# A change to a kernel

A Trainium2 kernel in Tile. Each change is traced through the code before it is run; then its result is given, and at the end why.

## The inputs

From the reference program:

~~~python
kernel_name = 'mk_gnn_preln_d2_gnn_r8_15b216'
~~~

The reference program's inputs, by name, type and shape:

~~~text
x: float32 [12500, 128]
src: int32 [400000]
dst: int32 [400000]
edge_attr_64: float32 [400000, 64]
edge_type_8: int32 [400000]
edge_weight1: float32 [400000, 1]
L0_gnn_We1: float32 [320, 32]
L0_gnn_be1: float32 [32]
L0_gnn_We2: float32 [32, 128]
L0_gnn_be2: float32 [128]
L0_gnn_Wn1: float32 [256, 64]
L0_gnn_bn1: float32 [64]
L0_gnn_Wn2: float32 [64, 128]
L0_gnn_bn2: float32 [128]
L1_gnn_W: float32 [8, 128, 128]
L1_gnn_b: float32 [8, 128]
~~~

## The kernel

This version passes the check below.

~~~python
from contextlib import ExitStack
import concourse.bass as bass
import concourse.tile as tile
from concourse import mybir
from concourse.bass import ds
from concourse._compat import with_exitstack
F32 = mybir.dt.float32
F32R = mybir.dt.float32r
BF16 = mybir.dt.bfloat16
I32 = mybir.dt.int32
AF = mybir.ActivationFunctionType
OP = mybir.AluOpType
AX = mybir.AxisListType
ENG = mybir.EngineType
PSUM = bass.MemoryType.PSUM
DRAM = bass.MemoryType.DRAM
P = 128
D = 128
DE = 64
R = 8
N = 12500
E = 400000
EPS = 1e-5
NJ = -(-N // P)
NP = P * NJ
GJ = 7
CT = 8
CE = CT * P
SC = 3
ST = SC * CT
NT = -(-E // P)
NC = -(-E // CE)
NS = -(-NC // SC)
NSP = NS + NS % 2
NCP = NSP * SC
NTP = NCP * CT
CR = next(i for i in range(P, 0, -1) if NCP % i == 0)
CQ = NCP // CR
WB = 42
WR = 3 * WB
T0 = 12 * CT
NONE = 16384
@with_exitstack
def gnn_kernel(
    ctx: ExitStack,
    tc: tile.TileContext,
    x: bass.AP,
    src: bass.AP,
    dst_t: bass.AP,
    et: bass.AP,
    ew: bass.AP,
    dst_c: bass.AP,
    dst_s: bass.AP,
    ea: bass.AP,
    we1: bass.AP,
    be1: bass.AP,
    we2: bass.AP,
    be2: bass.AP,
    wn1: bass.AP,
    bn1: bass.AP,
    wn2: bass.AP,
    bn2: bass.AP,
    w: bass.AP,
    b: bass.AP,
    eye: bass.AP,
    iota: bass.AP,
    nodes: bass.AP,
    out: bass.AP,
):
    nc = tc.nc
    block = nc.cur_bb
    queues = {}
    def traced():
        return len(block.bb.instructions)
    def in_order(start, *engines):
        for i in block.bb.instructions[start:]:
            if i.engine in engines:
                if i.engine in queues:
                    tc.add_manual_dep(
                        i, queues[i.engine].name,
                        mybir.DependencyInfo(mybir.DependencyClass.NoSync,
                                             mybir.DependencyReason.DATA), reason="in order")
                queues[i.engine] = i
    start = traced()
    const = ctx.enter_context(tc.tile_pool(name="const", bufs=1))
    dram = ctx.enter_context(tc.tile_pool(name="dram", bufs=1, space=DRAM))
    tab_a = dram.tile([NP, 32], F32, name="tab_a")
    tab_cb = dram.tile([NP * 3, 96], BF16, name="tab_cb")
    agg0_d = dram.tile([NP + P, D], F32, name="agg0_d")
    x1_d = dram.tile([NP + P, D], F32, name="x1_d")
    agg_d = dram.tile([NP + P, D], F32, name="agg_d")
    tab_h = dram.tile([NP + P, R * D], F32, name="tab_h")
    rel_d = dram.tile([NCP, CE], BF16, name="rel_d")
    ends_d = dram.tile([2, NCP], F32, name="ends_d")
    span_d = dram.tile([1, NSP], F32, name="span_d")
    ident = const.tile([P, P], F32, name="ident")
    w_node = const.tile([P, P], F32, name="w_node")
    eps_t = const.tile([P, 1], F32, name="eps_t")
    nc.vector.memset(eps_t, EPS)
    src0 = const.tile([P, T0], I32, name="src0")
    src_sb = const.tile([P, NTP], I32, name="src_sb")
    iota_f = const.tile([P, P], F32, name="iota_f")
    nid = const.tile([WR, 1], F32, name="nid")
    nid_b = const.tile([WR, CE], BF16, name="nid_b")
    w_ea = const.tile([P, 64], F32, name="w_ea")
    w_e2 = const.tile([P, 4, D], F32, name="w_e2")
    w_msg = const.tile([P, 64], F32, name="w_msg")
    w_n2 = const.tile([P, 2 * D], F32, name="w_n2")
    b_e1 = const.tile([P, 1], F32, name="b_e1")
    b_e2 = const.tile([P, 1], F32, name="b_e2")
    b_n1 = const.tile([P, 1], F32, name="b_n1")
    b_n2 = const.tile([P, D], F32, name="b_n2")
    w_f = const.tile([P, R * D], F32, name="w_f")
    b_f = const.tile([P, R * D], F32, name="b_f")
    ew_sb = const.tile([P, NTP], F32, name="ew_sb")
    hidx_sb = const.tile([P, NTP], I32, name="hidx_sb")
    rel_t = const.tile([P, NTP], F32, name="rel_t")
    rel_s = const.tile([P, NTP], F32, name="rel_s")
    cidx = const.tile([1, NCP], I32, name="cidx")
    span = const.tile([1, NSP], I32, name="span")
    reach = const.tile([1, NSP], I32, name="reach")
    bad = const.tile([1, 1], I32, name="bad")
    base = const.tile([P, NSP], F32, name="base")
    gpool = ctx.enter_context(tc.tile_pool(name="gather", bufs=1))
    x_g = x[0:NP, :].rearrange("(p j) d -> p j d", j=NJ)
    a_g = tab_a.rearrange("(p j) d -> p j d", j=NJ)
    cb_g = tab_cb.rearrange("(p j q) d -> p j (q d)", j=NJ, q=3)
    groups, g = [], 0
    while g < NJ:
        n = min(GJ if g else 4, NJ - g)
        groups.append((g, n))
        g += n
    def zero(zeros, table):
        rows = table.rearrange("(p j) d -> p j d", p=P)
        for g in range(0, NJ + 1, 4):
            n = min(4, NJ + 1 - g)
            nc.sync.dma_start(rows[:, g:g + n, :], zeros[:, :n, :])
            yield
    kept = tc.tile_pool(name="n0k", bufs=1)
    keep = kept.__enter__()
    with tc.tile_pool(name="n0", bufs=2) as pool, \
            tc.tile_pool(name="n0_ps", bufs=4, space=PSUM) as psum:
        warm = pool.tile([P, 1], F32, name="warm")
        nc.scalar.activation(warm, eps_t, AF.Sqrt)
        xs = []
        for i, (g, n) in enumerate(groups):
            xg = pool.tile([P, GJ, D], F32, name="xg", bufs=7)
            nc.sync.dma_start(xg[:, :n, :], x_g[:, g:g + n, :])
            xs.append(xg)
            if i == 0:
                nc.scalar.dma_start(ident, eye)
                nc.scalar.dma_start(w_node[:, 0:32], we1[0:D, :])
                nc.scalar.dma_start(w_node[:, 32:96], wn1[0:D, :])
                nc.scalar.dma_start(w_node[:, 96:128], we1[D:2 * D, :])
        nc.sync.dma_start(src0, src[:, 0:T0])
        acbs, xms, quads = [], [], []
        DVE_CENTRES = (0, len(groups) - 2, len(groups) - 1)
        def products():
            i, q, m, hT = quads.pop(0)
            (acb, rs), (g, n) = acbs[i], groups[i]
            pn = psum.tile([P, 4, P], F32, name="pn")
            for j in range(m):
                nc.tensor.matmul(pn[:, j, :], hT[:, j, :], w_node, start=True, stop=True)
            if i > len(groups) // 2 and q % 8:
                nc.vector.tensor_copy(acb[:, q:q + m, :], pn[:, :m, :])
            else:
                nc.scalar.copy(acb[:, q:q + m, :], pn[:, :m, :])
            if q + m == n:
                at = pool.tile([P, GJ, 32], F32, name="at")
                nc.vector.tensor_tensor(at[:, :n, :], acb[:, :, 0:32],
                                        rs[:, :, None].to_broadcast([P, n, 32]), op=OP.mult)
                nc.sync.dma_start(a_g[:, g:g + n, :], at[:, :n, :])
        def turned(i):
            n = groups[i][1]
            for q in range(0, n, 4):
                m = min(4, n - q)
                pt = psum.tile([P, 4, P], F32, name="pt")
                for j in range(m):
                    nc.tensor.transpose(pt[:, j, :], xms[i][:, q + j, :], ident)
                hT = pool.tile([P, 4, P], F32, name="hT", bufs=4)
                nc.scalar.activation(hT[:, :m, :], pt[:, :m, :], AF.Relu)
                quads.append((i, q, m, hT))
                if len(quads) > 2:
                    products()
        for i, (xg, (g, n)) in enumerate(zip(xs, groups)):
            if i % 4 == 0:
                g0 = g
                st = pool.tile([P, 4 * GJ, 6], F32, name="st")
                rs = keep.tile([P, 4 * GJ], F32, name=f"rs{g}")
            k = g - g0
            for j in range(n):
                nc.vector.bn_stats(st[:, k + j, :], xg[:, j, :])
            mean = pool.tile([P, GJ], F32, name="mean", bufs=4)
            nc.vector.tensor_add(mean[:, :n], st[:, k:k + n, 1], st[:, k:k + n, 4])
            nc.vector.tensor_scalar(mean[:, :n], mean[:, :n], 0.5, None, op0=OP.mult)
            xm = pool.tile([P, GJ, D], F32, name="xm", bufs=6)
            eng = nc.vector if i in DVE_CENTRES else nc.gpsimd
            eng.tensor_tensor(xm[:, :n, :], xg[:, :n, :],
                              mean[:, :n, None].to_broadcast([P, n, D]), op=OP.subtract)
            if i % 4 == 3 or i == len(groups) - 1:
                m = k + n
                dm = pool.tile([P, 4 * GJ], F32, name="dm")
                nc.vector.tensor_sub(dm[:, :m], st[:, :m, 1], st[:, :m, 4])
                var = pool.tile([P, 4 * GJ], F32, name="var")
                nc.vector.tensor_add(var[:, :m], st[:, :m, 2], st[:, :m, 5])
                sq = pool.tile([P, 4 * GJ], F32, name="sq")
                nc.vector.scalar_tensor_tensor(sq[:, :m], dm[:, :m], 0.25 * D, dm[:, :m],
                                               op0=OP.mult, op1=OP.mult)
                nc.vector.tensor_add(var[:, :m], var[:, :m], sq[:, :m])
                sd = pool.tile([P, 4 * GJ], F32, name="sd")
                nc.scalar.activation(sd[:, :m], var[:, :m], AF.Sqrt, bias=eps_t, scale=1.0 / D)
                nc.vector.reciprocal(rs[:, :m], sd[:, :m])
            acb = keep.tile([P, n, P], F32, name=f"acb{g}")
            acbs.append((acb, rs[:, k:k + n]))
            xms.append(xm)
            if i >= 3:
                turned(i - 3)
        for i in range(max(0, len(groups) - 3), len(groups)):
            turned(i)
        while quads:
            products()
    with tc.tile_pool(name="n1", bufs=2) as pool:
        nc.scalar.dma_start(iota_f, iota)
        nc.scalar.dma_start(nid, nodes)
        nc.vector.tensor_copy(nid_b, nid.to_broadcast([WR, CE]))
        nc.vector.memset(w_ea, 0.0)
        nc.vector.memset(w_e2, 0.0)
        nc.vector.memset(w_n2, 0.0)
        for i in range(2):
            nc.scalar.dma_start(w_ea[64 * i:64 * i + 64, 32 * i:32 * i + 32],
                                we1[2 * D:2 * D + DE, :])
            nc.scalar.dma_start(w_n2[64 * i:64 * i + 64, D * i:D * i + D], wn2)
            nc.scalar.dma_start(b_n1[64 * i:64 * i + 64, :], bn1)
        for i in range(4):
            nc.scalar.dma_start(w_e2[32 * i:32 * i + 32, i, :], we2)
            nc.scalar.dma_start(b_e1[32 * i:32 * i + 32, :], be1)
        nc.scalar.dma_start(w_msg, wn1[D:2 * D, :])
        nc.scalar.dma_start(b_e2, be2)
        nc.scalar.dma_start(b_n2, bn2.to_broadcast([P, D]))
        rows = pool.tile([CR, CQ, CE], I32, name="rows", bufs=1)
        nc.sync.dma_start(rows, dst_c.rearrange("(s c) e -> s c e", c=CQ))
        lo = pool.tile([CR, CQ], F32, name="lo", bufs=1)
        hi = pool.tile([CR, CQ], F32, name="hi", bufs=1)
        nc.vector.tensor_reduce(lo, rows, AX.X, OP.min)
        nc.sync.dma_start(ends_d[0:1, :].rearrange("o (s c) -> (o s) c", c=CQ), lo)
        rel = pool.tile([CR, CQ, CE], BF16, name="rel", bufs=1)
        nc.vector.tensor_sub(rel, rows, lo[:, :, None].to_broadcast([CR, CQ, CE]))
        nc.sync.dma_start(rel_d.rearrange("(s c) e -> s c e", c=CQ), rel)
        nc.vector.scalar_tensor_tensor(rows, rows, float(N), rows, op0=OP.is_lt, op1=OP.mult)
        nc.vector.tensor_reduce(hi, rows, AX.X, OP.max)
        nc.sync.dma_start(ends_d[1:2, :].rearrange("o (s c) -> (o s) c", c=CQ), hi)
        nc.sync.dma_start(src_sb, src)
        def split(i):
            (acb, rs), (g, n) = acbs[i], groups[i]
            cb = pool.tile([P, GJ, 96], F32, name="cb", bufs=3)
            nc.vector.tensor_tensor(cb[:, :n, :], acb[:, :, 32:128],
                                    rs[:, :, None].to_broadcast([P, n, 96]), op=OP.mult)
            cs = pool.tile([P, GJ, 3, 96], BF16, name="cs", bufs=3)
            nc.scalar.copy(cs[:, :n, 0, :], cb[:, :n, :])
            nc.vector.tensor_sub(cb[:, :n, :], cb[:, :n, :], cs[:, :n, 0, :])
            nc.scalar.copy(cs[:, :n, 1, :], cb[:, :n, :])
            nc.vector.tensor_sub(cs[:, :n, 2, :], cb[:, :n, :], cs[:, :n, 1, :])
            nc.sync.dma_start(cb_g[:, g:g + n, :],
                              cs[:, :n, :, :].rearrange("p j q d -> p j (q d)"))
        half = len(groups) // 2
        for i in range(half):
            split(i)
        los = pool.tile([1, NCP], F32, name="los", bufs=1)
        his = pool.tile([1, NCP], F32, name="his", bufs=1)
        nc.sync.dma_start(los, ends_d[0:1, :])
        nc.sync.dma_start(his, ends_d[1:2, :])
        slo = pool.tile([1, NSP], F32, name="slo", bufs=1)
        shi = pool.tile([1, NSP], F32, name="shi", bufs=1)
        nc.vector.tensor_scalar(cidx, los, 3.0, None, op0=OP.mult)
        nc.vector.tensor_reduce(slo, los.rearrange("o (s c) -> o s c", c=SC), AX.X, OP.min)
        nc.vector.tensor_reduce(shi, his.rearrange("o (s c) -> o s c", c=SC), AX.X, OP.max)
        nc.vector.tensor_copy(span, slo)
        nc.sync.dma_start(span_d, slo)
        nc.sync.dma_start(rel_s.bitcast(I32), dst_s)
        for i in range(half, len(groups) - 1):
            split(i)
        nc.sync.dma_start(base, span_d.to_broadcast([P, NSP]))
        nc.vector.tensor_sub(rel_s.rearrange("p (s t) -> p s t", t=ST),
                             rel_s.bitcast(I32).rearrange("p (s t) -> p s t", t=ST),
                             base[:, :, None].to_broadcast([P, NSP, ST]))
        split(len(groups) - 1)
        v1 = pool.tile([1, NCP], F32, name="v1", bufs=1)
        vs = pool.tile([1, 5], F32, name="vs", bufs=1)
        nc.vector.scalar_tensor_tensor(v1, his, 1.0 - WB, los, op0=OP.add, op1=OP.subtract)
        nc.vector.tensor_reduce(vs[:, 0:1], v1[:, :NC], AX.X, OP.max)
        v2 = pool.tile([1, NSP], F32, name="v2", bufs=1)
        nc.vector.tensor_sub(v2, shi, slo)
        nc.vector.tensor_scalar(reach, v2, 1.0, None, op0=OP.add)
        nc.vector.tensor_scalar(v2, v2, 1.0 - P, None, op0=OP.add)
        nc.vector.tensor_reduce(vs[:, 1:2], v2[:, :NS], AX.X, OP.max)
        v3 = pool.tile([1, NS - 1], F32, name="v3", bufs=1)
        nc.vector.tensor_sub(v3, slo[:, 1:NS], slo[:, :NS - 1])
        nc.vector.tensor_scalar(v3, v3, -float(P), None, op0=OP.add)
        nc.vector.tensor_reduce(vs[:, 2:3], v3, AX.X, OP.max)
        nc.vector.tensor_copy(vs[:, 3:4], slo[:, 0:1])
        nc.vector.tensor_scalar(vs[:, 4:5], slo[:, NS - 1:NS], -1.0, float(N - P),
                                op0=OP.mult, op1=OP.add)
        vm = pool.tile([1, 1], F32, name="vm", bufs=1)
        nc.vector.tensor_reduce(vm, vs, AX.X, OP.max)
        nc.vector.tensor_scalar(bad, vm, 0.0, None, op0=OP.is_gt)
    kept.__exit__(None, None, None)
    in_order(start, ENG.SP)
    def gather_a(idx):
        gb = gpool.tile([P, CT, 32], F32, name="gb", bufs=16)
        for t in range(CT):
            nc.gpsimd.indirect_dma_start(
                out=gb[:, t, :], out_offset=None, in_=tab_a,
                in_offset=bass.IndirectOffsetOnAxis(ap=idx(t), axis=0))
        return gb
    class Edges:
        def __init__(self, pool, psum):
            self.pool, self.psum = pool, psum
        def load(self, c, row):
            self.eat = self.pool.tile([P, 512], F32, name="eat", bufs=5)
            nc.sync.dma_start(self.eat, ea[ds(c, 1), :, :].rearrange("o k e -> (o k) e"))
            self.win = self.pool.tile([WR, 96], BF16, name="win", bufs=8)
            nc.sync.dma_start(self.win, tab_cb[ds(row, WR), :])
        def load_rel(self, c):
            self.relb = self.pool.tile([WR, CE], BF16, name="relb", bufs=4)
            nc.sync.dma_start(self.relb, rel_d[c:c + 1, :].to_broadcast([WR, CE]))
        def ends_T(self):
            self.ohT = self.pool.tile([WR, CE], BF16, name="ohT", bufs=4)
            nc.vector.tensor_tensor(self.ohT, self.relb, nid_b, op=OP.is_equal)
        def ends_T_of(self, c, node):
            dstb = self.pool.tile([WR, CE], I32, name="dstb")
            nc.sync.dma_start(dstb, dst_c[ds(c, 1), :].to_broadcast([WR, CE]))
            self.ohT = self.pool.tile([WR, CE], BF16, name="ohT", bufs=4)
            nc.vector.tensor_scalar(self.ohT, dstb, node, None, op0=OP.is_equal)
        def first(self):
            self.pre = self.psum.tile([P, 256], F32, name="pre")
            for i in range(2):
                nc.tensor.matmul(self.pre[64 * i:64 * i + 64, :], w_ea,
                                 self.eat[:, 256 * i:256 * i + 256], start=True, stop=False)
            for a in range(4):
                nc.tensor.matmul(self.pre[32 * a:32 * a + 32, :], self.win[:, 64:96],
                                 self.ohT[:, 256 * a:256 * a + 256], start=False, stop=True)
        def first_src(self, gb):
            agT = self.pool.tile([P, 256], F32, name="agT", bufs=2)
            nc.vector.transpose(agT, gb.rearrange("p t f -> p (t f)"))
            self.z = self.pool.tile([P, 256], F32, name="z", bufs=2)
            nc.vector.tensor_add(self.z, self.pre, agT)
        def first_end(self):
            self.h1 = self.pool.tile([P, 256], F32, name="h1", bufs=2)
            nc.scalar.activation(self.h1, self.z, AF.Relu, bias=b_e1)
        def second(self):
            self.em = []
            for h in range(2):
                pm = self.psum.tile([P, 512], F32, name=f"pm{h}")
                for i in range(2):
                    a = 2 * h + i
                    nc.tensor.matmul(pm[:, 256 * i:256 * i + 256], w_e2[:, a, :], self.h1,
                                     start=True, stop=True)
                em = self.pool.tile([P, 512], F32, name=f"em{h}", bufs=2)
                nc.scalar.activation(em, pm, AF.Relu, bias=b_e2)
                self.em.append(em)
        def third(self):
            u = self.psum.tile([P, 512], F32, name="u")
            for h in range(2):
                nc.tensor.matmul(u[64 * h:64 * h + 64, :], self.win[:, 0:64],
                                 self.ohT[:, 512 * h:512 * h + 512], start=True, stop=False)
            for h in range(2):
                nc.tensor.matmul(u[64 * h:64 * h + 64, :], w_msg, self.em[h],
                                 start=False, stop=True)
            self.h2 = self.pool.tile([P, 512], F32, name="h2", bufs=2)
            nc.scalar.activation(self.h2, u, AF.Relu, bias=b_n1)
        def fourth(self):
            self.pqs = []
            for k in range(2):
                pq = self.psum.tile([P, 4, D], F32, name=f"pq{k}")
                for i in range(2):
                    nc.tensor.matmul(pq[:, 2 * i:2 * i + 2, :],
                                     self.h2[:, P * (2 * k + i):P * (2 * k + i) + P], w_n2,
                                     start=True, stop=True)
                self.pqs.append(pq)
        def fourth_sum(self):
            self.nm = self.pool.tile([P, CT, 2, D], F32R, name="nm", bufs=2)
            self.vs = []
            for k, pq in enumerate(self.pqs):
                v = self.pool.tile([P, 4, D], F32, name="v", bufs=2)
                nc.vector.tensor_add(v, pq, b_n2[:, None, :].to_broadcast([P, 4, D]))
                nc.scalar.activation(self.nm[:, 4 * k:4 * k + 4, 0, :], v, AF.Relu)
                self.vs.append(v)
        def fourth_end(self):
            for k, v in enumerate(self.vs):
                nm = self.nm[:, 4 * k:4 * k + 4, :, :]
                nc.vector.scalar_tensor_tensor(nm[:, :, 1, :], v, 0.0, nm[:, :, 0, :],
                                               op0=OP.max, op1=OP.subtract)
        def ends(self, rel):
            self.oh = self.pool.tile([P, CT, P], F32R, name="oh", bufs=2)
            nc.vector.tensor_tensor(self.oh, iota_f[:, None, :].to_broadcast([P, CT, P]),
                                    rel[:, :, None].to_broadcast([P, CT, P]), op=OP.is_equal)
        def fifth(self, acc, start, stop):
            for i in range(CT):
                nc.tensor.matmul(acc, self.oh[:, i, :],
                                 self.nm[:, i, :, :].rearrange("p q d -> p (q d)"),
                                 start=(start and i == 0), stop=(stop and i == CT - 1))
    def window0(pool, row, n):
        aw = pool.tile([P, D], F32, name="aw0", bufs=2)
        nc.sync.dma_start(aw[:n, :], agg0_d[ds(row, n), :])
        return aw
    def add0(pool, aw, acc, n):
        a2 = pool.tile([P, D], F32, name="a20", bufs=2)
        nc.vector.tensor_add(a2[:n, :], aw[:n, :], acc[:n, 0:D])
        nc.vector.tensor_add(a2[:n, :], a2[:n, :], acc[:n, D:2 * D])
        return a2
    def deviation(pool, xt):
        st = pool.tile([P, 6], F32, name="st1", bufs=3)
        nc.vector.bn_stats(st, xt)
        mv = pool.tile([P, 2], F32, name="mv1", bufs=3)
        nc.vector.bn_aggr(mv, st)
        sd = pool.tile([P, 1], F32, name="sd1", bufs=3)
        nc.scalar.activation(sd, mv[:, 1:2], AF.Sqrt, bias=eps_t)
        return mv, sd
    def normed(pool, xt, mv, sd):
        rs = pool.tile([P, 1], F32, name="rs1", bufs=3)
        nc.vector.reciprocal(rs, sd)
        t = pool.tile([P, D], F32, name="t1", bufs=3)
        nc.vector.tensor_scalar(t, xt, mv[:, 0:1], rs, op0=OP.subtract, op1=OP.mult)
        return t
    def plus_normed(pool, xt, mv, sd):
        x0 = pool.tile([P, D], F32, name="x0")
        nc.vector.scalar_tensor_tensor(x0, normed(pool, xt, mv, sd), 0.0, xt,
                                       op0=OP.max, op1=OP.add)
        return x0
    def rows_h(pool, psum, row, x0, aw, banks):
        x1 = pool.tile([P, D], F32, name="x1", bufs=2)
        nc.vector.tensor_add(x1, x0, aw)
        nc.sync.dma_start(x1_d[ds(row, P), :], x1)
        nc.sync.dma_start(out[ds(row, P), :], x1)
        mv, sd = deviation(pool, x1)
        yield
        t = normed(pool, x1, mv, sd)
        yield
        pt = psum.tile([P, 512], F32, name=banks[0])
        nc.tensor.transpose(pt[:, 0:P], t, ident)
        hT = pool.tile([P, P], F32, name="hT1", bufs=2)
        nc.scalar.activation(hT, pt[:, 0:P], AF.Relu)
        ht = pool.tile([P, R * D], F32, name="ht1", bufs=2)
        for k in range(2):
            cols = slice(512 * k, 512 * k + 512)
            yield
            ph = psum.tile([P, 512], F32, name=banks[1 + k])
            nc.tensor.matmul(ph, hT, w_f[:, cols], start=True, stop=True)
            yield
            nc.vector.tensor_add(ht[:, cols], ph, b_f[:, cols])
        nc.sync.dma_start(tab_h[ds(row, P), :], ht)
    with tc.tile_pool(name="e0", bufs=2) as pool, \
            tc.tile_pool(name="e0_ps", bufs=1, space=PSUM) as psum:
        start = traced()
        chunks, spans = {}, {}
        active = []
        def node_step():
            if active and next(active[0], "done") == "done":
                active.pop(0)
        def load(c):
            e = Edges(pool, psum)
            row = nc.values_load(cidx[0:1, c:c + 1], engines=[ENG.SP], min_val=0,
                                 max_val=3 * (N - 1),
                                 skip_runtime_bounds_check_because="a chunk's least dst is a node")
            e.load_rel(c)
            e.load(c, nc.s_assert_within(
                row, 0, 3 * (NP - WB), skip_runtime_bounds_check_because="WB < NP - N"))
            chunks[c] = e
        def prepare():
            nc.sync.dma_start(w_f.rearrange("i (r o) -> i r o", r=R), w.rearrange("r i o -> i r o"))
            yield
            nc.sync.dma_start(b_f, b.to_broadcast([P, R * D]))
            yield
            for s in range(0, NSP, NSP // 4):
                m = min(NSP // 4, NSP - s)
                cols = slice(s * ST, (s + m) * ST)
                nc.sync.dma_start(hidx_sb[:, cols], et[:, cols])
                yield
                nc.sync.dma_start(rel_t[:, cols].bitcast(I32), dst_t[:, cols])
                yield
                nc.sync.dma_start(ew_sb[:, cols], ew[:, cols])
                nc.vector.scalar_tensor_tensor(hidx_sb[:, cols], src_sb[:, cols], float(R),
                                               hidx_sb[:, cols], op0=OP.mult, op1=OP.add)
                yield
                nc.vector.tensor_sub(rel_t[:, cols].rearrange("p (s t) -> p s t", t=ST),
                                     rel_t[:, cols].bitcast(I32).rearrange("p (s t) -> p s t", t=ST),
                                     base[:, s:s + m, None].to_broadcast([P, m, ST]))
                yield
            nc.sync.dma_start(x1_d[NP:NP + P, :], zeros[:, 0, :])
            yield from zero(zeros, agg_d)
        class Span:
            def __init__(self, s):
                self.row = nc.values_load(
                    span[0:1, s:s + 1], engines=[ENG.SP], min_val=0, max_val=N - 1,
                    skip_runtime_bounds_check_because="a span's least dst is a node")
                self.xt = pool.tile([P, D], F32, name="xt")
                nc.sync.dma_start(self.xt, x[ds(self.row, P), :])
            def deviate(self):
                self.mv, self.sd = deviation(pool, self.xt)
            def begin(self):
                self.x0 = plus_normed(pool, self.xt, self.mv, self.sd)
                self.aw = window0(pool, self.row, P)
            def end(self, left):
                a2 = add0(pool, self.aw, self.acc, P)
                if left:
                    nc.sync.dma_start(agg0_d[ds(self.row, P), :], a2)
                banks = (("pre", "pm0", "pm1"), ("ph", "ph", "u"), ("ph", "ph", "ph"))
                steps = rows_h(pool, psum, self.row, self.x0, a2, banks[min(left, 2)])
                active.append(steps)
                if left:
                    node_step()
                else:
                    next(steps)
                    next(steps)
        def sum_up(c):
            s, k = divmod(c, SC)
            of = spans[s]
            if k == 0:
                of.acc = psum.tile([P, 2 * D], F32, name="acc")
            stop = k == SC - 1 or c == NC - 1
            chunks.pop(c).fifth(of.acc, k == 0, stop)
            return spans.pop(s) if stop else None
        def gathered(c):
            idx = src0 if c * CT < T0 else src_sb
            return gather_a(lambda t: idx[:, c * CT + t:c * CT + t + 1])
        def ends(c):
            chunks[c].ends(rel_s[:, c * CT:(c + 1) * CT])
        def valued(c):
            chunks[c].fourth_sum()
            chunks[c].fourth_end()
        prepared = prepare()
        AHEAD = 3
        for c in range(min(AHEAD, NC)):
            load(c)
        zeros = pool.tile([P, 4, D], F32, name="zeros", bufs=1)
        nc.vector.memset(zeros, 0.0)
        for _ in zero(zeros, agg0_d):
            pass
        chunks[0].ends_T()
        L = NC - 1
        for i in range(L):
            if i + AHEAD < NC:
                load(i + AHEAD)
            if i % SC == 0 and i:
                spans[i // SC - 1] = Span(i // SC - 1)
            gb = gathered(i)
            chunks[i].first()
            if i > 0:
                chunks[i - 1].second()
            whole = sum_up(i - 3) if i > 2 else None
            chunks[i].first_src(gb)
            if i > 1:
                chunks[i - 2].fourth()
            if i > 0:
                chunks[i - 1].third()
            chunks[i].first_end()
            chunks[i + 1].ends_T()
            if i > 1:
                ends(i - 2)
            node_step()
            if i > 1:
                valued(i - 2)
            if i % SC == 0 and i:
                spans[i // SC - 1].deviate()
            if whole:
                whole.end(NC - (i - 2))
            if i % SC == 1 and i > 1:
                spans[i // SC - 1].begin()
            node_step()
            next(prepared, None)
        def ended(c):
            whole = sum_up(c)
            if whole:
                whole.end(L - c)
                if L - c:
                    spans[c // SC + 1].begin()
        for s in range((L - 1) // SC, NS):
            if s not in spans:
                spans[s] = Span(s)
                spans[s].deviate()
        spans[(L - 1) // SC].begin()
        gb = gathered(L)
        chunks[L].first()
        chunks[L - 1].second()
        node_step()
        ended(L - 3)
        chunks[L - 2].fourth()
        chunks[L - 1].third()
        node_step()
        ends(L - 2)
        valued(L - 2)
        node_step()
        ended(L - 2)
        ends(L - 1)
        ends(L)
        chunks[L - 1].fourth()
        chunks[L].first_src(gb)
        chunks[L].first_end()
        node_step()
        chunks[L].second()
        valued(L - 1)
        node_step()
        ended(L - 1)
        node_step()
        chunks[L].third()
        node_step()
        chunks[L].fourth()
        chunks[L].fourth_sum()
        node_step()
        chunks[L].fourth_end()
        node_step()
        ended(L)
        while active:
            node_step()
        in_order(start, ENG.SP, ENG.DVE, ENG.Activation, ENG.PE)
    tab_hr = tab_h[0:N, :].rearrange("n (r o) -> (n r) o", r=R)
    def gather_h(pool, idx):
        hg = pool.tile([P, D], F32, name="hg", bufs=24)
        nc.gpsimd.indirect_dma_start(
            out=hg, out_offset=None, in_=tab_hr,
            in_offset=bass.IndirectOffsetOnAxis(ap=idx, axis=0))
        return hg
    def sums(pool, iota_p, acc, hg, rel, ew_t, start, stop):
        oh = pool.tile([P, P], F32, name="oh1", bufs=4)
        nc.vector.tensor_scalar(oh, iota_p, rel, ew_t, op0=OP.is_equal, op1=OP.mult)
        nc.tensor.matmul(acc, oh, hg, start=start, stop=stop)
    def add_out(pool, acc, row):
        aw = pool.tile([P, D], F32, name="aw")
        nc.sync.dma_start(aw, agg_d[ds(row, P), :])
        xw = pool.tile([P, D], F32, name="xw1")
        nc.sync.dma_start(xw, x1_d[ds(row, P), :])
        a2 = pool.tile([P, D], F32, name="a2")
        nc.vector.tensor_add(a2, aw, acc)
        nc.sync.dma_start(agg_d[ds(row, P), :], a2)
        o = pool.tile([P, D], F32, name="o")
        nc.vector.scalar_tensor_tensor(o, a2, 0.0, xw, op0=OP.max, op1=OP.add)
        nc.sync.dma_start(out[ds(row, P), :], o)
    def windows(step, layer):
        with tc.For_i(0, NS, 1) as s:
            far = nc.values_load(
                reach[0:1, ds(s, 1)], min_val=1, max_val=N,
                skip_runtime_bounds_check_because="a span's dst are nodes")
            least_dst = nc.values_load(
                span[0:1, ds(s, 1)], engines=[ENG.SP], min_val=0, max_val=N - 1,
                skip_runtime_bounds_check_because="a span's least dst is a node")
            body = layer(s)
            with tc.For_i(0, far, step) as off:
                body(nc.s_assert_within(
                    least_dst + off, 0, N - 1,
                    skip_runtime_bounds_check_because="a window starts no later than a dst"))
    def span_of(pool, s, name, v, dtype):
        c = pool.tile([P, ST], dtype, name=name)
        nc.vector.tensor_copy(c, v[:, ds(s * ST, ST)])
        return c
    def again():
        with tc.tile_pool(name="g0", bufs=1) as pool:
            zeros = pool.tile([P, 4, D], F32, name="zeros")
            nc.vector.memset(zeros, 0.0)
            for table in (agg0_d, agg_d):
                for _ in zero(zeros, table):
                    pass
        with tc.tile_pool(name="g1", bufs=2) as pool, \
                tc.tile_pool(name="g1_ps", bufs=1, space=PSUM) as psum:
            def layer0(s):
                srci = span_of(pool, s, "srci", src_sb, I32)
                rel = span_of(pool, s, "rel0", rel_s, F32)
                node = pool.tile([WR, 1], F32, name="node")
                nc.vector.tensor_add(node, nid, base[0:WR, ds(s, 1)])
                def body(row):
                    acc = psum.tile([P, 2 * D], F32, name="acc")
                    for k in range(SC):
                        c = s * SC + k
                        e = Edges(pool, psum)
                        e.load(c, row * 3)
                        e.ends_T_of(c, node)
                        e.first()
                        e.first_src(gather_a(lambda t: srci[:, k * CT + t:k * CT + t + 1]))
                        e.first_end()
                        e.second()
                        e.third()
                        e.fourth()
                        e.fourth_sum()
                        e.fourth_end()
                        e.ends(rel[:, k * CT:(k + 1) * CT])
                        e.fifth(acc, k == 0, k == SC - 1)
                    a2 = add0(pool, window0(pool, row, WB), acc, WB)
                    nc.sync.dma_start(agg0_d[ds(row, WB), :], a2[:WB, :])
                    nc.vector.tensor_scalar(node, node, float(WB), None, op0=OP.add)
                    nc.vector.tensor_scalar(rel, rel, -float(WB), None, op0=OP.add)
                return body
            windows(WB, layer0)
            with tc.For_i(0, NP, P) as row:
                xt = pool.tile([P, D], F32, name="xt")
                nc.sync.dma_start(xt, x[ds(row, P), :])
                x0 = plus_normed(pool, xt, *deviation(pool, xt))
                for _ in rows_h(pool, psum, row, x0, window0(pool, row, P), ("ph", "ph", "ph")):
                    pass
        with tc.tile_pool(name="g2", bufs=2) as pool, \
                tc.tile_pool(name="g2_acc", bufs=2, space=PSUM) as accp:
            def layer1(s):
                hidx = span_of(pool, s, "hidx", hidx_sb, I32)
                ews = span_of(pool, s, "ews", ew_sb, F32)
                rel = span_of(pool, s, "rel1", rel_t, F32)
                def body(row):
                    acc = accp.tile([P, D], F32, name="acc1")
                    for t in range(ST):
                        sums(pool, iota_f, acc, gather_h(pool, hidx[:, t:t + 1]),
                             rel[:, t:t + 1], ews[:, t:t + 1], t == 0, t == ST - 1)
                    add_out(pool, acc, row)
                    nc.vector.tensor_scalar(rel, rel, -float(P), None, op0=OP.add)
                return body
            windows(P, layer1)
    def layer1_once():
        with tc.tile_pool(name="e1", bufs=2) as pool, \
                tc.tile_pool(name="e1_io", bufs=1, space=PSUM) as iop, \
                tc.tile_pool(name="e1_acc", bufs=2, space=PSUM) as accp:
            iota_p = iop.tile([P, P], F32, name="iota_p")
            nc.scalar.copy(iota_p, iota_f)
            for s in range(NS):
                row = nc.values_load(
                    span[0:1, s:s + 1], engines=[ENG.SP], min_val=0, max_val=N - 1,
                    skip_runtime_bounds_check_because="a span's least dst is a node")
                acc = accp.tile([P, D], F32, name="acc1")
                t1 = min(NT, (s + 1) * ST)
                for t in range(s * ST, t1):
                    hg = gather_h(pool, hidx_sb[:, t:t + 1])
                    sums(pool, iota_p, acc, hg, rel_t[:, t:t + 1], ew_sb[:, t:t + 1],
                         t == s * ST, t == t1 - 1)
                add_out(pool, acc, row)
    flag = nc.values_load(bad[0:1, 0:1], min_val=0, max_val=1,
                          skip_runtime_bounds_check_because="it is 0 or 1")
    with tc.If(flag < 1) as holds:
        layer1_once()
    with holds.Else():
        again()
def arrays_of(a):
    import numpy as np
    def pad(v, n, fill):
        p = np.full((n,) + v.shape[1:], fill, v.dtype)
        p[:len(v)] = v
        return p
    def by_tile(v):
        return v.reshape(NTP, P).T
    n = NTP * P
    src = pad(a["src"], n, 0)
    dst = pad(a["dst"], n, NONE)
    et = pad(a["edge_type_8"], n, 0)
    ew = pad(a["edge_weight1"].reshape(-1), n, 0)
    ea = pad(a["edge_attr_64"], NS * SC * CE, 0)
    g = {k[7:]: v for k, v in a.items() if k.startswith("L0_gnn_")}
    given = {
        "x": pad(a["x"], NP + P, 0),
        "src": by_tile(src),
        "dst_t": by_tile(dst),
        "et": by_tile(et),
        "ew": by_tile(ew),
        "dst_c": dst.reshape(NCP, CT, 4, 32).transpose(0, 2, 1, 3).reshape(NCP, CE),
        "dst_s": dst.reshape(NCP, 2, 4, 2, 2, 32).transpose(2, 5, 0, 4, 1, 3).reshape(P, NTP),
        "ea": ea.reshape(NS * SC, CT, 2, 2, 32, DE).transpose(0, 3, 5, 2, 1, 4)
                .reshape(NS * SC, P, 512),
        "we1": g["We1"],
        "be1": g["be1"].reshape(-1, 1),
        "we2": g["We2"],
        "be2": g["be2"].reshape(-1, 1),
        "wn1": g["Wn1"],
        "bn1": g["bn1"].reshape(-1, 1),
        "wn2": g["Wn2"],
        "bn2": g["bn2"].reshape(1, -1),
        "w": a["L1_gnn_W"],
        "b": a["L1_gnn_b"].reshape(1, -1),
        "eye": np.eye(P, dtype=np.float32),
        "iota": np.tile(np.arange(P, dtype=np.float32), (P, 1)),
        "nodes": (np.arange(WR) // 3).astype(np.float32).reshape(-1, 1),
    }
    return {f"in_{k}": np.ascontiguousarray(v) for k, v in given.items()}
def kernel(**inputs):
    import numpy as np
    import concourse.bacc as bacc
    from concourse.bass_utils import run_bass_kernel_spmd
    arrays = arrays_of({k: np.asarray(v) for k, v in inputs.items()})
    nc = bacc.Bacc("TRN2", target_bir_lowering=False, num_devices=1)
    args = [nc.dram_tensor(name, v.shape, mybir.dt.from_np(v.dtype), kind="ExternalInput").ap()
            for name, v in arrays.items()]
    args.append(nc.dram_tensor("out_0", (NP + P, D), F32, kind="ExternalOutput").ap())
    with tile.TileContext(nc) as tc:
        gnn_kernel(tc, *args)
    r = run_bass_kernel_spmd(nc, [arrays], core_ids=[0])
    return r.results[0]["out_0"][:N]
~~~

## The check

Each version is built for the chip and then run in the instruction-level simulator with its race detector on. The run must end, and the outputs must be finite and agree with the reference within bounds. A version can fail by a data race, a semaphore race, a deadlock, NaN or inf, wrong values, a read of memory that it has not written, or a refusal by the build. The simulator fills memory that was never written with NaN and refuses most reads of bytes that still belong to an earlier tile. Tile gives a tile its slot at its first write; tiles of one tag take their slots in the order in which the code first writes them, while other ready work may be reordered; a deadlock over slots is found when the kernel is built.

## Change 1, to the kernel above

~~~diff
--- before.py
+++ after.py
@@ -624,13 +624,17 @@
         oh = pool.tile([P, P], F32, name="oh1", bufs=4)
         nc.vector.tensor_scalar(oh, iota_p, rel, ew_t, op0=OP.is_equal, op1=OP.mult)
         nc.tensor.matmul(acc, oh, hg, start=start, stop=stop)
-    def add_out(pool, acc, row):
+    def window1(pool, row):
         aw = pool.tile([P, D], F32, name="aw")
         nc.sync.dma_start(aw, agg_d[ds(row, P), :])
         xw = pool.tile([P, D], F32, name="xw1")
         nc.sync.dma_start(xw, x1_d[ds(row, P), :])
+        return aw, xw
+    def add_out(pool, aw, xw, accs, row):
         a2 = pool.tile([P, D], F32, name="a2")
-        nc.vector.tensor_add(a2, aw, acc)
+        for acc in accs:
+            nc.vector.tensor_add(a2, aw, acc)
+            aw = a2
         nc.sync.dma_start(agg_d[ds(row, P), :], a2)
         o = pool.tile([P, D], F32, name="o")
         nc.vector.scalar_tensor_tensor(o, a2, 0.0, xw, op0=OP.max, op1=OP.add)
@@ -706,27 +710,66 @@
                     for t in range(ST):
                         sums(pool, iota_f, acc, gather_h(pool, hidx[:, t:t + 1]),
                              rel[:, t:t + 1], ews[:, t:t + 1], t == 0, t == ST - 1)
-                    add_out(pool, acc, row)
+                    add_out(pool, *window1(pool, row), (acc,), row)
                     nc.vector.tensor_scalar(rel, rel, -float(P), None, op0=OP.add)
                 return body
             windows(P, layer1)
     def layer1_once():
+        EWS = 8
         with tc.tile_pool(name="e1", bufs=2) as pool, \
-                tc.tile_pool(name="e1_io", bufs=1, space=PSUM) as iop, \
-                tc.tile_pool(name="e1_acc", bufs=2, space=PSUM) as accp:
-            iota_p = iop.tile([P, P], F32, name="iota_p")
+                tc.tile_pool(name="e1_ps", bufs=2, space=PSUM) as psum:
+            start = traced()
+            io_p = psum.tile([P, P + 2 * EWS * ST], F32, name="io_p", bufs=1)
+            iota_p = io_p[:, 0:P]
             nc.scalar.copy(iota_p, iota_f)
-            for s in range(NS):
-                row = nc.values_load(
-                    span[0:1, s:s + 1], engines=[ENG.SP], min_val=0, max_val=N - 1,
-                    skip_runtime_bounds_check_because="a span's least dst is a node")
-                acc = accp.tile([P, D], F32, name="acc1")
-                t1 = min(NT, (s + 1) * ST)
-                for t in range(s * ST, t1):
-                    hg = gather_h(pool, hidx_sb[:, t:t + 1])
-                    sums(pool, iota_p, acc, hg, rel_t[:, t:t + 1], ew_sb[:, t:t + 1],
-                         t == s * ST, t == t1 - 1)
-                add_out(pool, acc, row)
+            groups = [(s, g, min(CT, min(NT, (s + 1) * ST) - g))
+                      for s in range(NS) for g in range(s * ST, min(NT, (s + 1) * ST), CT)]
+            def ends(i):
+                if i == len(groups):
+                    return None
+                s, g, n = groups[i]
+                oh = pool.tile([P, CT, P], F32R, name="oh8", bufs=3)
+                nc.vector.tensor_tensor(oh[:, :n, :], iota_p[:, None, :].to_broadcast([P, n, P]),
+                                        rel_t[:, g:g + n, None].to_broadcast([P, n, P]),
+                                        op=OP.is_equal)
+                return oh
+            oh = ends(0)
+            for i, (s, g, n) in enumerate(groups):
+                first = g == s * ST
+                last = g + n == min(NT, (s + 1) * ST)
+                if first and s % EWS == 0:
+                    m = min(EWS * ST, NT - g)
+                    g0 = g
+                    ew_p = io_p[:, P + s // EWS % 2 * EWS * ST:][:, :m]
+                    nc.scalar.copy(ew_p, ew_sb[:, g:g + m])
+                if first:
+                    row = nc.values_load(
+                        span[0:1, s:s + 1], engines=[ENG.SP], min_val=0, max_val=N - 1,
+                        skip_runtime_bounds_check_because="a span's least dst is a node")
+                    aw, xw = window1(pool, row)
+                    acc = psum.tile([P, 512], F32, name="acc1")
+                hg = pool.tile([P, CT, D], F32, name="hg8", bufs=4)
+                for k in range(n):
+                    nc.gpsimd.indirect_dma_start(
+                        out=hg[:, k, :], out_offset=None, in_=tab_hr,
+                        in_offset=bass.IndirectOffsetOnAxis(ap=hidx_sb[:, g + k:g + k + 1],
+                                                            axis=0))
+                v = psum.tile([P, CT, D], F32, name="v1")
+                nc.vector.tensor_tensor(
+                    v[:, :n, :], hg[:, :n, :],
+                    ew_p[:, g - g0:g - g0 + n, None].to_broadcast([P, n, D]), op=OP.mult)
+                hm = pool.tile([P, CT, 2, D], F32R, name="hm")
+                nc.scalar.copy(hm[:, :n, 0, :], v[:, :n, :])
+                oh1 = ends(i + 1)
+                nc.vector.tensor_sub(hm[:, :n, 1, :], v[:, :n, :], hm[:, :n, 0, :])
+                for k in range(n):
+                    nc.tensor.matmul(acc[:, 0:2 * D], oh[:, k, :],
+                                     hm[:, k, :, :].rearrange("p q d -> p (q d)"),
+                                     start=first and k == 0, stop=last and k == n - 1)
+                oh = oh1
+                if last:
+                    add_out(pool, aw, xw, (acc[:, 0:D], acc[:, D:2 * D]), row)
+            in_order(start, ENG.SP, ENG.DVE, ENG.Activation, ENG.PE)
     flag = nc.values_load(bad[0:1, 0:1], min_val=0, max_val=1,
                           skip_runtime_bounds_check_because="it is 0 or 1")
     with tc.If(flag < 1) as holds:
~~~

### Trace

1. The hunks, in order.
- Hunk 1: `add_out` is split. `window1` loads `aw` and `xw`; `add_out` takes them and a tuple `accs`, adding each into `a2`.
- Hunk 2a: the `again()` call becomes `add_out(pool, *window1(pool, row), (acc,), row)`.
- Hunk 2b: one PSUM pool `e1_ps` with bufs=2. New tags: `io_p` (bufs=1), `acc1` [P,512], `v1` [P,8,128]; SBUF tags `oh8`, `hg8`, `hm`.
- Hunk 2c: `iota_p` and `ew_p` are slices of `io_p`, both written by ScalarE.
- Hunk 2d: groups of 8 tiles; VectorE forms `oh` and `v`; `hm` is split into two halves; the matmuls write 256 columns; `in_order` is called at the end.

2. Constants. NT = 400000/128 = 3125, NC = 391, NS = 131, ST = 24, NSP = 132, NTP = 3168. Span 130 starts at tile 3120 and ends at min(3125, 3144) = 3125, so it has one group, (130, 3120, 5). It has `first` and `last` both true. There are 130·3 + 1 = 391 groups, which equals NC.

3. Does PSUM fit? `io_p` has 128 + 2·8·24 = 512 fp32 columns = 2048 B, one bank, bufs=1. `acc1` is 2048 B × 2 = 2 banks. `v1` is 8·128·4 = 4096 B × 2 = 4 banks. The total is 14336 B of 16384 B, 7 of 8 banks. The `e0_ps` pool has closed. Each matmul writes `acc[:, 0:2 * D]`, 256 columns inside one bank.

4. SBUF per partition: `oh8` 4 KiB × 3, `hg8` 4 KiB × 4, `hm` 8 KiB × 2, and four small tags at 512 B × 2 each, 48 KiB in all. `const` holds four arrays of 3168 × 4 B plus `src_sb` (about 62 KiB) and about 20 KiB more. `gb` takes 16 KiB. The sum is about 146 KiB, far below 208 KiB.

5. Are the operands legal? The Trainium skill, "PSUM — Partial Sum Buffer", states that a VectorE instruction may take at most one tensor input from PSUM, and that VectorE and ScalarE writes to PSUM need 4-byte dtypes.
- `ends`: `iota_p` in PSUM, `rel_t` in SBUF, output in SBUF. One PSUM input.
- `v`: `hg` in SBUF, `ew_p` in PSUM, output fp32 in PSUM. One PSUM input; the output is not an input.
- `tensor_sub(hm[:, :n, 1, :], v, hm[:, :n, 0, :])`: one PSUM input.
- `tensor_add(a2, aw, acc)`: one PSUM input on each trip.
- `nc.scalar.copy(ew_p, ...)` and the `iota_p` copy write fp32.
- `v[:, :8, :]` spans two banks, contiguous along the partition. The Trainium skill, "Advanced Engine Details and Errata", states that trn2 reads several banks in one instruction. Whether the builder limits a VectorE write over two banks is not stated there; the one-bank limit given is for matmul outputs, and no matmul writes `v`.
- GpSimd gathers touch only `hg`, `hidx_sb` and DRAM. Both matmul operands are F32R, each produced by an engine write into an F32R tile.

6. The halves of `ew_p`. `s // EWS % 2 * EWS * ST` evaluates left to right to 0 or 192.
- s=0: columns 128..320, m=192, g0=0.
- s=8: columns 320..512, g0=192.
- s=16: columns 128..320 again.
- s=128: 16 % 2 = 0, g0=3072, m = min(192, 53) = 53.
- The last group reads `ew_p[:, 48:53]`, inside the 53 written columns.
- A middle group, s=7 with g=184, reads 184:192, the end of the half.

`ew_p` and `g0` are set on trip 0 before the first read. The rewrite at s=16 overwrites bytes that VectorE read for spans 0–7; they are one tile, so the write is ordered after those reads.

7. Is there a bank conflict on `io_p`? The s=8 copy by ScalarE writes columns 320..512 while VectorE reads `iota_p` and the other half in the same bank. The PSUM page warns that disjoint columns, and even two reads, collide. Tile serialises any same-bank pair of two engines within one tensor, and all three slices belong to `io_p`. The same holds for `v`: the ScalarE copy reads it, then `tensor_sub` reads it, and the sub also depends on `hm[:, :n, 0, :]`, which that copy writes. For `acc`, the adds read bytes that all matmuls of the span write.

8. Can the slots deadlock under `in_order`? VectorE order on trip i is: `v`(i), `ends(i+1)`, sub(i), then `add_out` if last.
- `oh8`, 3 slots: oh(i+1) needs oh(i−2) freed by matmuls(i−2), which need sub(i−2), earlier.
- `hg8`, 4 slots: freed by `v`(i−4).
- `v1`, 2 slots: freed by sub(i−2).
- `hm`, 2 slots: copy(i) needs matmuls(i−2).
- `acc1`, `aw`, `xw1`: span s needs `add_out`(s−2).

Every wait points backward in trace order. If it sees the branch's instructions, the new `in_order` call also links the first instruction of each listed engine to `queues[...]` from the `e0` section. `traced()` reads `block.bb`, bound at kernel entry; how it behaves inside `tc.If` is not printed. If it sees none of the branch's instructions no edges are added, and correctness rests on the data edges of steps 6, 7 and 9; if it sees them, the edges follow trace order.

9. Does the early window load read a stale `agg_d`? Windows of neighbouring spans overlap. `window1` for span s+1 is traced at its first group, after `add_out`(s) at the last group of span s, which holds `nc.sync.dma_start(agg_d[ds(row, P), :], a2)`. `agg_d` is a DRAM pool tile, so the load has a read-after-write edge on that store. The `out` store of span s+1 needs `o`, hence `a2`, hence `aw`. That chain ends at the `agg_d` store of span s, not its `out` store; the two `out` stores are ordered by the tracked write-after-write on `out`, an order that this diff leaves untouched.

10. Unwritten memory on the last group, n=5. `oh`, `hg`, `v` and `hm` are written and read on `[:, :5]` only. `acc[:, 256:512]` is never read. `start=first and k == 0` writes all 128 partitions × 256 columns. `ends(391)` returns None and is never used. `rel_t` and `ew_sb` columns up to 3125 are written by `prepare`, unchanged.

11. Values. The old sum was Σ onehot·ew·h. The new one has v = h·ew, `hm[0]` = rounded v, `hm[1]` = v − `hm[0]`. `oh` is 0 or 1, exact. The two column halves are summed by the loop: `a2 = aw + acc[:, 0:D]`, then `aw = a2` and `a2 = a2 + acc[:, D:2D]`, in place. The result equals the old sum up to a small rounding. The rebinding of `aw` is local to `add_out`.

12. The Else branch: one `acc`, one add, the same two loads in the same place inside `body`.

13. Weighing. No fault was followed to a failure. Space fits, each VectorE instruction has at most one PSUM input, and slot waits point backward. The riskiest new access is `nc.scalar.copy(ew_p, ew_sb[:, g:g + m])` into the bank that VectorE keeps reading; it is closed by `io_p = psum.tile(...)` being one tile holding both slices. The remaining risks are a refusal of the two-bank VectorE write or of `in_order` edges inside the branch, neither shown by the printed lines. The forecast is a pass.

Verdict before the run: it passes the check (chance of passing: 74 in 100).

### Result

The version passed the check. It also gave the right result on a Trainium2 chip.

## Why change 1 passed

A near version was refused by the build:

~~~text
ValueError: Not enough space for pool "e1_ps" with 18 kb per partition, max_allocated=0 in MemoryType.PSUM. There was 8 banks left
  Pool allocated at kernel.py:720
  line 828, in kernel: gnn_kernel(tc, *args)
~~~

From that version to this one:

~~~diff
--- before.py
+++ after.py
@@ -720,5 +720,6 @@
                 tc.tile_pool(name="e1_ps", bufs=2, space=PSUM) as psum:
             start = traced()
-            iota_p = psum.tile([P, P], F32, name="iota_p", bufs=1)
+            io_p = psum.tile([P, P + 2 * EWS * ST], F32, name="io_p", bufs=1)
+            iota_p = io_p[:, 0:P]
             nc.scalar.copy(iota_p, iota_f)
             groups = [(s, g, min(CT, min(NT, (s + 1) * ST) - g))
@@ -740,6 +741,6 @@
                     m = min(EWS * ST, NT - g)
                     g0 = g
-                    ew_p = psum.tile([P, EWS * ST], F32, name="ew_p")
-                    nc.scalar.copy(ew_p[:, :m], ew_sb[:, g:g + m])
+                    ew_p = io_p[:, P + s // EWS % 2 * EWS * ST:][:, :m]
+                    nc.scalar.copy(ew_p, ew_sb[:, g:g + m])
                 if first:
                     row = nc.values_load(
~~~

The tightest place in the new `layer1_once` is PSUM space, in the pool `e1_ps`. The Trainium skill, "PSUM — Partial Sum Buffer", gives 8 banks of 2 KiB per partition, and Tile pads each PSUM tile to whole banks.

In the near version `iota_p` ([P, P], 512 B, bufs=1) took 1 bank. `ew_p` ([P, EWS * ST], 768 B, the pool's bufs=2) took 2, `acc1` took 2, and `v1` (4096 B × 2) took 4. That is 9 banks, the "18 kb per partition" of the message, against "8 banks left". The unpadded bytes sum to only 14336 B, so the padding caused the refusal.

The line that keeps it right is `io_p = psum.tile([P, P + 2 * EWS * ST], F32, name="io_p", bufs=1)`: 128 + 384 = 512 fp32 columns, exactly one bank in place of three. The total is 1 + 2 + 4 = 7 banks. The double buffering of `ew_p` becomes the offset `s // EWS % 2 * EWS * ST`, 0 or 192.

The packing has ScalarE writing the bank that VectorE reads, a collision by the same page. Both slices belong to one tile, and Tile serialises two engines on one bank of a tile. The race detector found nothing, and the chip run gave the right result.

The trace in hindsight. Step 3 decided it: 1 + 2 + 4 = 7 of 8 banks, the sum that the near version overran with 9. Step 7 closed the bank sharing on `io_p`.

Step 5 left open a limit on a VectorE write over two banks; `v[:, :8, :]` built and ran correctly. Step 8 rested on the unprinted behaviour of `traced()` inside `tc.If`; the pass shows no refusal or deadlock, but not whether edges were added. Step 9 assumed, without a printed line, that writes to `out` are tracked; the race detector reported none. Step 12, the Else branch, is not shown to have run.

To carry over. When a change adds tags to a PSUM pool, count each tag as its size rounded up to whole 2 KiB banks times its bufs, including the pool's default, against the 8 banks less those that other open PSUM pools hold. If small tiles are packed into one bank to fit, check that they are slices of a single tile and recompute the slice offsets for the first, wrapping and last trips.
